# Deformable-convolution tap pipeline: single-accumulator corner sum in three rotating buffers, offset convolution spread over the taps

A Trainium2 kernel in raw Bass, reviewed for correctness before it was run.

## The reference

~~~python
import numpy as np
import jax
import jax.numpy as jnp
def _softmax(x, axis=-1):
    return jax.nn.softmax(x, axis=axis)
def _gelu(x):
    return jax.nn.gelu(x, approximate=True)
def _silu(x):
    return jax.nn.silu(x)
def _sigmoid(x):
    return jax.nn.sigmoid(x)
def _layernorm(x, axis=-1, eps=1e-05):
    m = jnp.mean(x, axis=axis, keepdims=True)
    v = jnp.var(x, axis=axis, keepdims=True)
    return (x - m) / jnp.sqrt(v + eps)
def _scatter_add(tgt, idx, src, axis=0):
    return tgt.at[idx].add(src)
def _segment_sum(src, seg, n):
    return jax.ops.segment_sum(src, seg, n)
kernel_name = 'mk_conv_preact_d2_conv_nchw256_r2_2fc7af'
def setup_inputs(seed: int=0):
    np.random.seed(seed)
    _w = jnp.asarray
    def _rec_inputs():
        import jax
        import jax.numpy as jnp
        _gk = jax.random.key(seed)
        x = 1.648e-05 + 1 * jax.random.normal(jax.random.fold_in(_gk, 1), (4, 128, 48, 48), jnp.float32)
        return x
    x = _rec_inputs()
    def _L0_conv_setup():
        import jax, jax.numpy as jnp
        import numpy as np
        from jax import lax
        B, CHI, CHO, H, W = (4, 128, 128, 48, 48)
        K = 9
        BN_EPS = 1e-05
        def _bilinear_gather(img, py, px):
            Hin, Win = (img.shape[1], img.shape[2])
            y0 = jnp.floor(py)
            x0 = jnp.floor(px)
            ly = py - y0
            lx = px - x0
            y0i = y0.astype(jnp.int32)
            x0i = x0.astype(jnp.int32)
            def corner(yi, xi, wgt):
                valid = (yi >= 0) & (yi < Hin) & (xi >= 0) & (xi < Win)
                yc = jnp.clip(yi, 0, Hin - 1)
                xc = jnp.clip(xi, 0, Win - 1)
                v = img[:, yc, xc]
                return v * (wgt * valid.astype(wgt.dtype))[None]
            return corner(y0i, x0i, (1 - ly) * (1 - lx)) + corner(y0i, x0i + 1, (1 - ly) * lx) + corner(y0i + 1, x0i, ly * (1 - lx)) + corner(y0i + 1, x0i + 1, ly * lx)
        def _forward(x, w_offset, b_offset, w_conv, b_conv, gamma, beta):
            om = lax.conv_general_dilated(x, w_offset, window_strides=(1, 1), padding=((1, 1), (1, 1)), dimension_numbers=('NCHW', 'OIHW', 'NCHW'))
            om = om + b_offset[None, :, None, None]
            dy = om[:, 0:2 * K:2]
            dx = om[:, 1:2 * K:2]
            mask = jax.nn.sigmoid(om[:, 2 * K:])
            ky, kx = jnp.meshgrid(jnp.arange(3), jnp.arange(3), indexing='ij')
            ky = ky.reshape(K).astype(x.dtype)
            kx = kx.reshape(K).astype(x.dtype)
            hh = jnp.arange(x.shape[2], dtype=x.dtype)
            ww = jnp.arange(x.shape[3], dtype=x.dtype)
            py = dy + (hh[None, :, None] + ky[:, None, None] - 1.0)[None]
            px = dx + (ww[None, None, :] + kx[:, None, None] - 1.0)[None]
            cols = jax.vmap(_bilinear_gather)(x, py, px)
            cols = cols * mask[:, None]
            wk = w_conv.reshape(w_conv.shape[0], w_conv.shape[1], K)
            out = jnp.einsum('bckhw,ock->bohw', cols, wk) + b_conv[None, :, None, None]
            mu = out.mean(axis=(0, 2, 3))
            var = out.var(axis=(0, 2, 3))
            xh = (out - mu[None, :, None, None]) * lax.rsqrt(var + BN_EPS)[None, :, None, None]
            y = gamma[None, :, None, None] * xh + beta[None, :, None, None]
            return jax.nn.relu(y)
        key = jax.random.key(seed)
        k1, k2, k3 = jax.random.split(key, 3)
        x = jax.random.normal(k1, (B, CHI, H, W), dtype=jnp.float32)
        w_offset = jax.random.normal(k2, (3 * K, CHI, 3, 3), dtype=jnp.float32) * 0.01
        b_offset = jnp.zeros((3 * K,), dtype=jnp.float32)
        fan_in = CHI * K
        w_conv = jax.random.normal(k3, (CHO, CHI, 3, 3), dtype=jnp.float32) / np.sqrt(fan_in)
        b_conv = jnp.zeros((CHO,), dtype=jnp.float32)
        gamma = jnp.ones((CHO,), dtype=jnp.float32)
        beta = jnp.zeros((CHO,), dtype=jnp.float32)
        return {'x': x, 'w_offset': w_offset, 'b_offset': b_offset, 'w_conv': w_conv, 'b_conv': b_conv, 'gamma': gamma, 'beta': beta}
    _L0_conv_all = _L0_conv_setup()
    _L0_conv_in = {k: v for k, v in _L0_conv_all.items() if k in ('w_offset', 'b_offset', 'w_conv', 'b_conv', 'gamma', 'beta')}
    del _L0_conv_all
    def _L1_conv_setup():
        import jax, jax.numpy as jnp
        import numpy as np
        STRIDE = (1, 1)
        PADDING = ((1, 1), (1, 1))
        DILATION = (1, 1)
        GROUPS = 1
        key = jax.random.key(seed)
        k1, k2, k3 = jax.random.split(key, 3)
        N, C_in, H, W = (32, 128, 32, 32)
        C_out, kH, kW = (128, 3, 3)
        x = jax.random.normal(k1, (N, C_in, H, W), dtype=jnp.float32)
        fan_in = C_in * kH * kW
        weight = jax.random.normal(k2, (C_out, C_in, kH, kW), dtype=jnp.float32) / np.sqrt(fan_in)
        bias = jax.random.normal(k3, (C_out,), dtype=jnp.float32) * 0.01
        return {'x': x, 'weight': weight, 'bias': bias}
    _L1_conv_all = _L1_conv_setup()
    _L1_conv_in = {k: v for k, v in _L1_conv_all.items() if k in ('weight', 'bias')}
    del _L1_conv_all
    return {'x': x, 'L0_conv_w_offset': _L0_conv_in['w_offset'], 'L0_conv_b_offset': _L0_conv_in['b_offset'], 'L0_conv_w_conv': _L0_conv_in['w_conv'], 'L0_conv_b_conv': _L0_conv_in['b_conv'], 'L0_conv_gamma': _L0_conv_in['gamma'], 'L0_conv_beta': _L0_conv_in['beta'], 'L1_conv_weight': _L1_conv_in['weight'], 'L1_conv_bias': _L1_conv_in['bias']}
def reference(x, L0_conv_w_offset, L0_conv_b_offset, L0_conv_w_conv, L0_conv_b_conv, L0_conv_gamma, L0_conv_beta, L1_conv_weight, L1_conv_bias):
    import jax
    import jax.numpy as jnp
    def _L0_conv_ref(x, w_offset, b_offset, w_conv, b_conv, gamma, beta):
        import jax, jax.numpy as jnp
        import numpy as np
        from jax import lax
        B, CHI, CHO, H, W = (4, 128, 128, 48, 48)
        K = 9
        BN_EPS = 1e-05
        def _bilinear_gather(img, py, px):
            Hin, Win = (img.shape[1], img.shape[2])
            y0 = jnp.floor(py)
            x0 = jnp.floor(px)
            ly = py - y0
            lx = px - x0
            y0i = y0.astype(jnp.int32)
            x0i = x0.astype(jnp.int32)
            def corner(yi, xi, wgt):
                valid = (yi >= 0) & (yi < Hin) & (xi >= 0) & (xi < Win)
                yc = jnp.clip(yi, 0, Hin - 1)
                xc = jnp.clip(xi, 0, Win - 1)
                v = img[:, yc, xc]
                return v * (wgt * valid.astype(wgt.dtype))[None]
            return corner(y0i, x0i, (1 - ly) * (1 - lx)) + corner(y0i, x0i + 1, (1 - ly) * lx) + corner(y0i + 1, x0i, ly * (1 - lx)) + corner(y0i + 1, x0i + 1, ly * lx)
        def _forward(x, w_offset, b_offset, w_conv, b_conv, gamma, beta):
            om = lax.conv_general_dilated(x, w_offset, window_strides=(1, 1), padding=((1, 1), (1, 1)), dimension_numbers=('NCHW', 'OIHW', 'NCHW'))
            om = om + b_offset[None, :, None, None]
            dy = om[:, 0:2 * K:2]
            dx = om[:, 1:2 * K:2]
            mask = jax.nn.sigmoid(om[:, 2 * K:])
            ky, kx = jnp.meshgrid(jnp.arange(3), jnp.arange(3), indexing='ij')
            ky = ky.reshape(K).astype(x.dtype)
            kx = kx.reshape(K).astype(x.dtype)
            hh = jnp.arange(x.shape[2], dtype=x.dtype)
            ww = jnp.arange(x.shape[3], dtype=x.dtype)
            py = dy + (hh[None, :, None] + ky[:, None, None] - 1.0)[None]
            px = dx + (ww[None, None, :] + kx[:, None, None] - 1.0)[None]
            cols = jax.vmap(_bilinear_gather)(x, py, px)
            cols = cols * mask[:, None]
            wk = w_conv.reshape(w_conv.shape[0], w_conv.shape[1], K)
            out = jnp.einsum('bckhw,ock->bohw', cols, wk) + b_conv[None, :, None, None]
            mu = out.mean(axis=(0, 2, 3))
            var = out.var(axis=(0, 2, 3))
            xh = (out - mu[None, :, None, None]) * lax.rsqrt(var + BN_EPS)[None, :, None, None]
            y = gamma[None, :, None, None] * xh + beta[None, :, None, None]
            return jax.nn.relu(y)
        return _forward(x, w_offset, b_offset, w_conv, b_conv, gamma, beta)
    def _L1_conv_ref(x, weight, bias):
        import jax, jax.numpy as jnp
        import numpy as np
        STRIDE = (1, 1)
        PADDING = ((1, 1), (1, 1))
        DILATION = (1, 1)
        GROUPS = 1
        y = jax.lax.conv_general_dilated(x, weight, window_strides=STRIDE, padding=PADDING, rhs_dilation=DILATION, dimension_numbers=('NCHW', 'OIHW', 'NCHW'), feature_group_count=GROUPS)
        return y + bias[None, :, None, None]
    def _gn(v, G=32, eps=1e-05):
        B_, C_, H_, W_ = v.shape
        g = v.reshape(B_, G, C_ // G, H_, W_)
        m = jnp.mean(g, axis=(2, 3, 4), keepdims=True)
        s = jnp.var(g, axis=(2, 3, 4), keepdims=True)
        return ((g - m) / jnp.sqrt(s + eps)).reshape(v.shape)
    def _ln_c(v, eps=1e-06):
        m = jnp.mean(v, axis=1, keepdims=True)
        s = jnp.var(v, axis=1, keepdims=True)
        return (v - m) / jnp.sqrt(s + eps)
    def _ln_t(v, eps=1e-05):
        m = jnp.mean(v, axis=-1, keepdims=True)
        s = jnp.var(v, axis=-1, keepdims=True)
        return (v - m) / jnp.sqrt(s + eps)
    def _to_tokens(v):
        B_, C_, H_, W_ = v.shape
        return v.reshape(B_, C_, H_ * W_).transpose(0, 2, 1)
    def _from_tokens(t, like):
        B_, C_, H_, W_ = like.shape
        return t.transpose(0, 2, 1).reshape(B_, C_, H_, W_)
    x = x + _L0_conv_ref(_gn(x), L0_conv_w_offset, L0_conv_b_offset, L0_conv_w_conv, L0_conv_b_conv, L0_conv_gamma, L0_conv_beta)
    x = x + _L1_conv_ref(_gn(x), L1_conv_weight, L1_conv_bias)
    return x
_drawn_inputs = setup_inputs
def setup_inputs(seed=0):
    import zlib
    import numpy as np
    out = dict(_drawn_inputs(seed))
    spreads = {'L0_conv_b_offset': (0.0, 0.1),
     'L0_conv_b_conv': (0.0, 0.8),
     'L0_conv_gamma': (1.0, 0.2),
     'L0_conv_beta': (0.0, 0.1)}
    factors = {'L1_conv_bias': 8.0}
    for name, (base, spread) in spreads.items():
        noise = np.random.default_rng([zlib.crc32(name.encode()), seed]).standard_normal(out[name].shape)
        drawn = base * np.exp(spread * noise) if base else spread * noise
        out[name] = jnp.asarray(drawn.astype(out[name].dtype))
    for name, factor in factors.items():
        out[name] = (out[name] * factor).astype(out[name].dtype)
    return out
~~~

## The kernel before

This version passed the check below.

~~~python
import concourse.bass as bass
from concourse import mybir
from contextlib import ExitStack
F32 = mybir.dt.float32
I32 = mybir.dt.int32
ALU = mybir.AluOpType
ACT = mybir.ActivationFunctionType
P = 128
B, H, W = 4, 48, 48
HW = H * W
TAPS = 9
PW = W + 2
TILES = 3
CP = TILES * P
ROWS = CP // W
CHUNKS = HW // CP
PAIRS = CHUNKS // 2
ALL = B * CHUNKS
GROUP = 4
EPS = 1e-5
TT = 20
TG = 4
LEAD = 64
TABLE = LEAD + TT * P
ROUND = 12582912.0
NEWTON = 3
RSTEPS = 3 + 3 * NEWTON
LERPS = 2 * TILES
def build(nc, x_d, woff_d, wconv_d, w1_d, boff_d, par_d, grid_d, out_d):
    tables = [nc.dram_tensor(f"corner_table{b}", [TABLE, 4 * P], F32, kind="Internal").ap() for b in range(B)]
    with ExitStack() as ctx:
        def sb(name, shape, dt=F32):
            return ctx.enter_context(nc.sbuf_tensor(name, shape, dt))
        def ps(name):
            return ctx.enter_context(nc.psum_tensor(name, [P, 512], F32))
        def sem(name):
            return ctx.enter_context(nc.semaphore(name))
        x = sb("x", [P, B * HW])
        o = sb("o", [P, B * HW])
        xn = sb("xn", [P, B * PW, PW])
        xt = sb("xt", [P, 52 * PW])
        tok = sb("tok", [P, TT, P])
        g = sb("g", [P, TAPS, TILES, 4, P])
        acc = sb("acc", [P, 2, TILES, 2, P])
        cols = sb("cols", [P, 2, CP])
        woff = sb("woff", [P, TAPS, 27])
        wconv = sb("wconv", [P, TAPS, P])
        w1 = tok[:, 0:TAPS, :]
        boff = sb("boff", [27, 1])
        par = sb("par", [P, 5])
        grid = sb("grid", [P, CHUNKS, TILES, 18])
        ident = sb("ident", [P, P])
        gavg = sb("gavg", [P, P])
        om = sb("om", [27, CP])
        mask = sb("mask", [P, TILES, 9])
        pos = sb("pos", [P, TILES, 18])
        low = sb("low", [P, TILES, 18])
        frac = sb("frac", [P, TILES, 18])
        rest = sb("rest", [P, TILES, 18])
        my = sb("my", [P, 2, TILES, 9])
        idxf = sb("idxf", [P, TILES, 9])
        idx = sb("idx", [P, 2, TILES, 9], I32)
        wt = sb("wt", [P, 2, 4, TILES, 9])
        bst = sb("bst", [P, CHUNKS, 6])
        mv = sb("mv", [P, 2])
        dev = sb("dev", [P, 2])
        gn = sb("gn", [P, 2 * B, 2])
        ost = sb("ost", [P, ALL, 6])
        omv = sb("omv", [P, 2])
        rq = sb("rq", [P, 3])
        bna = sb("bna", [P, 4])
        OM, OT, TP0, TP1, CO0, CO1, PT0, PT1 = (ps(n) for n in ("OM", "OT", "TP0", "TP1", "CO0", "CO1", "PT0", "PT1"))
        TP, CO, PT = (TP0, TP1), (CO0, CO1), (PT0, PT1)
        ST = OT[:, 500:502]
        x0a_in, x0b_in, xr_in, wo_in, wc_in, w1_in, gr_in = (sem(n) for n in ("x0a_in", "x0b_in", "xr_in", "wo_in", "wc_in", "w1_in", "gr_in"))
        consts = sem("consts")
        st = sem("st")
        dv = sem("dv")
        gm_done = sem("gm_done")
        gn_ready = sem("gn_ready")
        mvr = sem("mvr")
        xt_ready = sem("xt_ready")
        xn_ready = sem("xn_ready")
        tok_turned = sem("tok_turned")
        tok_ready = sem("tok_ready")
        ends = sem("ends")
        tabled = sem("tabled")
        om_ready = sem("om_ready")
        om_copied = sem("om_copied")
        om_turned = sem("om_turned")
        mask_ready = sem("mask_ready")
        idx_ready = sem("idx_ready")
        gathered = [sem(f"gathered{k}") for k in range(TAPS)]
        scaled = sem("scaled")
        lerped = sem("lerped")
        turned = sem("turned")
        copied = sem("copied")
        conved = sem("conved")
        out_copied = sem("out_copied")
        granted = sem("granted")
        passed = sem("passed")
        ix = sem("ix")
        rs = sem("rs")
        ostat = sem("ostat")
        warm = sem("warm")
        bn_ready = sem("bn_ready")
        relued = sem("relued")
        summed = sem("summed")
        normed = sem("normed")
        conv1 = sem("conv1")
        fin = sem("fin")
        stored = sem("stored")
        block = ctx.enter_context(nc.Block())
        def interior(t, row, rows):
            return t[:, bass.ds(row, rows), 1:1 + W]
        def gn_of(n, i):
            return gn[:, bass.ds(n, 1), i]
        def rows_of(t, start, n):
            return t[:, bass.ds(start, n)].rearrange("p (r w) -> p r w", w=W)
        def alone(eng):
            eng.sem_inc(passed, 1)
        @block.sync
        def _(sp):
            sp.sem_inc(scaled, TAPS * LERPS)
            sp.sem_inc(lerped, TAPS * LERPS)
            sp.sem_inc(turned, TAPS)
            sp.sem_inc(copied, TAPS)
            sp.sem_inc(conved, TAPS)
            sp.sem_inc(out_copied, 2)
            sp.sem_inc(fin, 2)
            sp.sem_inc(granted, 1)
            sp.dma_start(x[:, 0:HW // 2], x_d[:, 0, 0:HW // 2]).then_inc(x0a_in, 16)
            sp.dma_start(x[:, HW // 2:HW], x_d[:, 0, HW // 2:]).then_inc(x0b_in, 16)
            sp.dma_start(woff[:], woff_d).then_inc(wo_in, 16)
            sp.dma_start(boff[:], boff_d).then_inc(wo_in, 16)
            sp.dma_start(grid[:], grid_d).then_inc(gr_in, 16)
            sp.dma_start(x[:, HW:].rearrange("p (b n) -> p b n", b=B - 1), x_d[:, 1:B]).then_inc(xr_in, 16)
            sp.dma_start(wconv[:], wconv_d).then_inc(wc_in, 16)
            sp.dma_start(par[:], par_d).then_inc(wc_in, 16)
            sp.wait_ge(consts, 11)
            zeros = acc[0:LEAD].rearrange("p a t h c -> p (a t h c)")[:, 0:4 * P]
            for b in range(B):
                sp.dma_start(tables[b][0:LEAD], zeros).then_inc(ends, 16)
                sp.dma_start(tables[b][TABLE - LEAD:TABLE], zeros).then_inc(ends, 16)
            sp.wait_ge(ends, 2 * B * 16)
            for b in range(B):
                for j in range(TT // TG):
                    sp.wait_ge(tok_ready, b * (TT // TG) + (j + 1))
                    for q in range(4):
                        shift = PW * (q // 2) + q % 2
                        row = LEAD + j * TG * P - shift
                        dst = tables[b][row:row + TG * P, q * P:(q + 1) * P]
                        sp.dma_start(dst.rearrange("(t p) c -> p t c", p=P), tok[:, j * TG:(j + 1) * TG, :]).then_inc(tabled, 16)
            sp.wait_ge(tabled, B * 16 * TT)
            sp.dma_start(w1, w1_d).then_inc(w1_in, 16)
            with sp.Fori(0, B * PAIRS) as i:
                sp.wait_ge(fin, 2 * i + 4)
                sp.dma_start(out_d[:, bass.ds(i * (2 * CP), 2 * CP)], x[:, bass.ds(i * (2 * CP), 2 * CP)]).then_inc(stored, 16)
            sp.wait_ge(stored, 16 * B * PAIRS)
        @block.gpsimd
        def _(pl):
            xn4 = xn[:].rearrange("p (b r) w -> p b r w", b=B)
            xt3 = xt[:].rearrange("p (r w) -> p r w", w=PW)
            pl.memset(xt3[:, 0:1], 0.0).then_inc(consts, 1)
            pl.memset(xt3[:, 1 + H:], 0.0).then_inc(consts, 1)
            pl.memset(xt3[:, 1:1 + H, 0:PW:PW - 1], 0.0).then_inc(consts, 1)
            pl.memset(xn4[:, :, 0:PW:PW - 1, :], 0.0).then_inc(consts, 1)
            pl.memset(xn4[:, :, 1:1 + H, 0:PW:PW - 1], 0.0).then_inc(consts, 1)
            pl.memset(acc[:], 0.0).then_inc(consts, 1)
            pl.memset(ident[:], 0.0).then_inc(consts, 1)
            pl.memset(gavg[:], 1.0 / GROUP).then_inc(consts, 1)
            pl.wait_ge(consts, 8)
            pl.affine_select(out=ident[:], in_=ident[:], compare_op=ALU.not_equal, fill=1.0, base=0,
                             pattern=[[-1, P]], channel_multiplier=1).then_inc(consts, 1)
            gv = gavg[:].rearrange("p (a b) -> p a b", b=GROUP)
            pl.affine_select(out=gv, in_=gv, compare_op=ALU.is_ge, fill=0.0, base=0,
                             pattern=[[-GROUP, P // GROUP], [0, GROUP]], channel_multiplier=1).then_inc(consts, 1)
            pl.wait_ge(consts, 10)
            pl.affine_select(out=gv, in_=gv, compare_op=ALU.is_ge, fill=0.0, base=GROUP - 1,
                             pattern=[[GROUP, P // GROUP], [0, GROUP]], channel_multiplier=-1).then_inc(consts, 1)
            for b in range(B):
                pl.wait_ge(tabled, (b + 1) * (16 * TT))
                with pl.Fori(0, PAIRS) as i:
                    for par2 in range(2):
                        c = 2 * i + (b * CHUNKS + par2)
                        pl.wait_ge(idx_ready, c + 1)
                        for k in range(TAPS):
                            pl.wait_ge(lerped, c * (TAPS * LERPS) + (k + 1) * LERPS)
                            alone(pl)
                            for t in range(TILES):
                                pl.indirect_dma_start(
                                    out=g[:, k, t].rearrange("p q c -> p (q c)"), out_offset=None, in_=tables[b],
                                    in_offset=bass.IndirectOffsetOnAxis(ap=idx[:, par2, t, k:k + 1], axis=0),
                                ).then_inc(gathered[k], 16)
        @block.tensor
        def _(pe):
            def group_stats(n):
                pe.wait_ge(mvr, 2 * n + 1)
                nc.tensor.matmul(ST[:, 0:1], gavg[:], mv[:, 0:1], start=True, stop=True).then_inc(gm_done, 1)
                pe.wait_ge(mvr, 2 * n + 2)
                nc.tensor.matmul(ST[:, 1:2], gavg[:], dev[:, 1:2], start=True, stop=True).then_inc(gm_done, 1)
            def turn_image(b):
                pe.wait_ge(xt_ready, b + 1)
                for j in range(TT // TG):
                    if j >= 2:
                        pe.wait_ge(tok_ready, b * (TT // TG) + (j - 1))
                    for t in range(TG):
                        n = (j * TG + t) * P
                        last = nc.tensor.transpose(PT[j % 2][:, t * P:(t + 1) * P], xt[:, n:n + P], ident[:])
                    last.then_inc(tok_turned, 1)
            def offset_conv(row):
                for k in range(TAPS):
                    last = nc.tensor.matmul(OM[0:27, 0:CP], woff[:, k, :],
                                            xn[:, bass.ds(row + k // 3, ROWS), k % 3:k % 3 + W],
                                            start=(k == 0), stop=(k == TAPS - 1))
                last.then_inc(om_ready, 1)
            def turn_offsets(n):
                pe.wait_ge(om_copied, n + 1)
                alone(pe)
                for t in range(TILES):
                    last = nc.tensor.transpose(OT[:, 32 * t:32 * t + 27], om[:, t * P:(t + 1) * P], ident[0:27, 0:27])
                last.then_inc(om_turned, 1)
            def conv_tap(c, k, par2):
                pe.wait_ge(copied, c * TAPS + (TAPS + k + 1))
                nc.tensor.matmul(CO[par2][:, 0:CP], wconv[:, k, :], cols[:, (par2 + k) % 2, :],
                                 start=(k == 0), stop=(k == TAPS - 1)).then_inc(conved, 1)
            def chunk(c, par2, row, ahead):
                if ahead:
                    offset_conv(row)
                pe.wait_ge(out_copied, c + 1)
                for k in range(TAPS):
                    pe.wait_ge(lerped, c * (TAPS * LERPS) + (TAPS * LERPS + (k + 1) * LERPS))
                    pe.wait_ge(copied, c * TAPS + (TAPS + k - 1))
                    for t in range(TILES):
                        for h in range(2):
                            last = nc.tensor.matmul(TP[(par2 + k) % 2][:, t * P:(t + 1) * P], acc[:, (par2 + k) % 2, t, h, :], ident[:],
                                                    start=(h == 0), stop=(h == 1))
                    last.then_inc(turned, 1)
                    if ahead and k == 1:
                        turn_offsets(c + 1)
                    if k:
                        conv_tap(c, k - 1, par2)
                conv_tap(c, TAPS - 1, par2)
            pe.wait_ge(consts, 11)
            group_stats(0)
            turn_image(0)
            pe.wait_ge(wo_in, 32)
            pe.wait_ge(xn_ready, 1)
            offset_conv(0)
            turn_offsets(0)
            with pe.Fori(1, B) as b:
                group_stats(b)
            pe.wait_ge(wc_in, 32)
            pe.wait_ge(granted, 1)
            with pe.Fori(0, B - 1) as b:
                turn_image(b + 1)
                pe.wait_ge(xn_ready, b + 2)
                alone(pe)
                with pe.Fori(0, PAIRS - 1) as i:
                    c = b * CHUNKS + 2 * i
                    chunk(c, 0, b * PW + i * (2 * ROWS) + ROWS, True)
                    chunk(c + 1, 1, b * PW + i * (2 * ROWS) + 2 * ROWS, True)
                c = b * CHUNKS + (CHUNKS - 2)
                chunk(c, 0, b * PW + (CHUNKS - 1) * ROWS, True)
                chunk(c + 1, 1, (b + 1) * PW, True)
            with pe.Fori(0, PAIRS - 1) as i:
                c = 2 * i + (B - 1) * CHUNKS
                chunk(c, 0, i * (2 * ROWS) + ((B - 1) * PW + ROWS), True)
                chunk(c + 1, 1, i * (2 * ROWS) + ((B - 1) * PW + 2 * ROWS), True)
            chunk(ALL - 2, 0, (B - 1) * PW + (CHUNKS - 1) * ROWS, True)
            chunk(ALL - 1, 1, None, False)
            def layer1_chunk(c, par2, row, normed_chunks):
                pe.wait_ge(normed, normed_chunks)
                pe.wait_ge(fin, c + 1)
                for k in range(TAPS):
                    last = nc.tensor.matmul(CO[par2][:, 0:CP], w1[:, k, :],
                                            xn[:, bass.ds(row + k // 3, ROWS), k % 3:k % 3 + W],
                                            start=(k == 0), stop=(k == TAPS - 1))
                last.then_inc(conv1, 1)
            def layer1(b, ahead):
                c = b * CHUNKS
                layer1_chunk(c, 0, b * PW, c + 2)
                layer1_chunk(c + 1, 1, b * PW + ROWS, c + 3)
                if ahead:
                    group_stats(b + (B + 1))
                with pe.Fori(1, PAIRS - 1) as i:
                    c = b * CHUNKS + 2 * i
                    layer1_chunk(c, 0, b * PW + i * (2 * ROWS), c + 2)
                    layer1_chunk(c + 1, 1, b * PW + i * (2 * ROWS) + ROWS, c + 3)
                layer1_chunk(b * CHUNKS + CHUNKS - 2, 0, b * PW + (CHUNKS - 2) * ROWS, b * CHUNKS + CHUNKS)
                layer1_chunk(b * CHUNKS + CHUNKS - 1, 1, b * PW + (CHUNKS - 1) * ROWS, b * CHUNKS + CHUNKS)
            pe.wait_ge(w1_in, 16)
            group_stats(B)
            with pe.Fori(0, B - 1) as b:
                layer1(b, True)
            layer1(B - 1, False)
        @block.scalar
        def _(act):
            def norm_xn(b):
                act.wait_ge(gn_ready, b + 1)
                nc.scalar.activation(interior(xn, b * PW + 1, H), rows_of(x, b * HW, HW), ACT.Identity,
                                     scale=gn_of(b, 0), bias=gn_of(b, 1)).then_inc(xn_ready, 1)
            def copy_tok(b):
                act.wait_ge(tabled, b * (16 * TT))
                copy_tok_banks(b)
            def copy_tok_banks(b):
                for j in range(TT // TG):
                    act.wait_ge(tok_turned, b * (TT // TG) + (j + 1))
                    nc.scalar.activation(tok[:, j * TG:(j + 1) * TG, :].rearrange("p t c -> p (t c)"), PT[j % 2][:], ACT.Copy).then_inc(tok_ready, 1)
            def copy_offsets(n):
                act.wait_ge(om_ready, n + 1)
                nc.scalar.activation(om[:], OM[0:27, 0:CP], ACT.Identity, bias=boff[:]).then_inc(om_copied, 1)
            def masks(n):
                act.wait_ge(om_turned, n + 1)
                nc.scalar.activation(mask[:], OT[:, 0:96].rearrange("p (t n) -> p t n", n=32)[:, :, 18:27], ACT.Sigmoid).then_inc(mask_ready, 1)
            def copy_cols(c, k, par2):
                act.wait_ge(turned, c * TAPS + (TAPS + k + 1))
                act.wait_ge(conved, c * TAPS + (TAPS + k - 1))
                nc.scalar.activation(cols[:, (par2 + k) % 2, :], TP[(par2 + k) % 2][:, 0:CP], ACT.Copy).then_inc(copied, 1)
            def chunk(c, par2, ahead):
                act.wait_ge(idx_ready, c + 1)
                for k in range(TAPS):
                    act.wait_ge(gathered[k], c * (16 * TILES) + 16 * TILES)
                    act.wait_ge(turned, c * TAPS + (TAPS + k - 1))
                    for t in range(TILES):
                        for h in range(2):
                            nc.scalar.activation(acc[:, (par2 + k) % 2, t, h, :], g[:, k, t, 2 * h, :], ACT.Copy,
                                                 scale=wt[:, par2, 2 * h, t, k:k + 1]).then_inc(scaled, 1)
                    if k:
                        copy_cols(c, k - 1, par2)
                    if ahead and k == 0:
                        copy_offsets(c + 1)
                    if ahead and k == 2:
                        masks(c + 1)
                copy_cols(c, TAPS - 1, par2)
                act.wait_ge(conved, c * TAPS + 2 * TAPS)
                nc.scalar.activation(o[:, bass.ds(c * CP, CP)], CO[par2][:, 0:CP], ACT.Identity, bias=par[:, 0:1]).then_inc(out_copied, 1)
            act.wait_ge(consts, 11)
            nc.scalar.activation(mask[:], acc[:, 0, :, 0, 0:9], ACT.Sigmoid).then_inc(warm, 1)
            act.wait_ge(x0b_in, 16)
            norm_xn(0)
            copy_tok_banks(0)
            act.wait_ge(wo_in, 32)
            copy_offsets(0)
            masks(0)
            act.wait_ge(granted, 1)
            act.wait_ge(wc_in, 32)
            act.wait_ge(xr_in, 16)
            with act.Fori(0, B - 1) as b:
                norm_xn(b + 1)
                copy_tok(b + 1)
                with act.Fori(0, PAIRS) as i:
                    chunk(b * CHUNKS + 2 * i, 0, True)
                    chunk(b * CHUNKS + 2 * i + 1, 1, True)
            with act.Fori(0, PAIRS - 1) as i:
                chunk(2 * i + (B - 1) * CHUNKS, 0, True)
                chunk(2 * i + ((B - 1) * CHUNKS + 1), 1, True)
            chunk(ALL - 2, 0, True)
            chunk(ALL - 1, 1, False)
            act.wait_ge(bn_ready, 1)
            with act.Fori(0, B) as b:
                with act.Fori(0, CHUNKS) as j:
                    s = b * HW + j * CP
                    nc.scalar.activation(o[:, bass.ds(s, CP)], o[:, bass.ds(s, CP)], ACT.Relu, scale=bna[:, 0:1], bias=bna[:, 1:2]).then_inc(relued, 1)
                act.wait_ge(gn_ready, b + (B + 1))
                with act.Fori(0, CHUNKS) as j:
                    nc.scalar.activation(interior(xn, b * PW + j * ROWS + 1, ROWS), rows_of(x, b * HW + j * CP, CP), ACT.Identity,
                                         scale=gn_of(b + B, 0), bias=gn_of(b + B, 1)).then_inc(normed, 1)
        @block.vector
        def _(dve):
            def rsqrt(n, out, var):
                done = [0]
                def step(ins):
                    done[0] += 1
                    ins.then_inc(rs, 1)
                    dve.wait_ge(rs, n * RSTEPS + done[0])
                v, y, t = rq[:, 0:1], rq[:, 1:2], rq[:, 2:3]
                step(nc.vector.tensor_scalar(v, var, EPS, None, ALU.add))
                step(nc.vector.tensor_scalar(t.bitcast(I32), v.bitcast(I32), 1, None, ALU.arith_shift_right))
                step(nc.vector.tensor_scalar(y.bitcast(I32), t.bitcast(I32), -1.0, float(0x5F3759DF), ALU.mult, ALU.add))
                for i in range(NEWTON):
                    step(nc.vector.tensor_tensor(t, y, y, ALU.mult))
                    step(nc.vector.scalar_tensor_tensor(t, t, -0.5, v, ALU.mult, ALU.mult))
                    step(nc.vector.scalar_tensor_tensor(out if i == NEWTON - 1 else y, t, 1.5, y, ALU.add, ALU.mult))
            def group_norm(n, s0, nr):
                dve.wait_ge(st, s0)
                alone(dve)
                nc.vector.bn_aggr(mv[:], bst[:].rearrange("p a b -> p (a b)")).then_inc(mvr, 1)
                dve.wait_ge(gm_done, 2 * n + 1)
                dve.wait_ge(mvr, 2 * n + 1)
                nc.vector.tensor_tensor(dev[:, 0:1], mv[:, 0:1], ST[:, 0:1], ALU.subtract).then_inc(dv, 1)
                dve.wait_ge(dv, n + 1)
                nc.vector.scalar_tensor_tensor(dev[:, 1:2], dev[:, 0:1], dev[:, 0:1], mv[:, 1:2], ALU.mult, ALU.add).then_inc(mvr, 1)
                dve.wait_ge(gm_done, 2 * n + 2)
                rsqrt(nr, gn_of(n, 0), ST[:, 1:2])
                nc.vector.scalar_tensor_tensor(gn_of(n, 1), ST[:, 0:1], -1.0, gn_of(n, 0), ALU.mult, ALU.mult).then_inc(gn_ready, 1)
            def statistics(b):
                s0 = b * CHUNKS
                for j in range(CHUNKS):
                    if isinstance(b, int) and j == CHUNKS // 2:
                        dve.wait_ge(x0b_in, 16)
                    nc.vector.bn_stats(bst[:, j, :], x[:, bass.ds(b * HW + j * CP, CP)]).then_inc(st, 1)
                group_norm(b, s0 + CHUNKS, b)
            def norm_xt(b):
                dve.wait_ge(gn_ready, b + 1)
                nc.vector.tensor_scalar(xt[:].rearrange("p (r w) -> p r w", w=PW)[:, 1:1 + H, 1:1 + W], rows_of(x, b * HW, HW),
                                        gn_of(b, 0), gn_of(b, 1), ALU.mult, ALU.add).then_inc(xt_ready, 1)
            STEPS = 14
            def indices(n, b, j, par2):
                done = [0]
                def step(ins):
                    done[0] += 1
                    ins.then_inc(ix, 1)
                    dve.wait_ge(ix, n * STEPS + done[0])
                dve.wait_ge(mask_ready, n + 1)
                ot = OT[:, 0:96].rearrange("p (t n) -> p t n", n=32)
                step(nc.vector.tensor_tensor(pos[:], ot[:, :, 0:18], grid[:, j] if isinstance(j, int) else grid[:, bass.ds(j, 1)].rearrange("p a t n -> p (a t) n"), ALU.add))
                step(nc.vector.tensor_scalar(pos[:], pos[:], -1.0, float(H), ALU.max, ALU.min))
                step(nc.vector.tensor_scalar(low[:], pos[:], -0.5, ROUND, ALU.add, ALU.add))
                step(nc.vector.tensor_scalar(low[:], low[:], -ROUND, -1.0, ALU.add, ALU.max))
                step(nc.vector.tensor_scalar(low[:], low[:], float(H - 1), None, ALU.min))
                step(nc.vector.tensor_tensor(frac[:], pos[:], low[:], ALU.subtract))
                step(nc.vector.tensor_scalar(rest[:], frac[:], -1.0, 1.0, ALU.mult, ALU.add))
                step(nc.vector.scalar_tensor_tensor(idxf[:], low[:, :, 0:9], float(PW), low[:, :, 9:18], ALU.mult, ALU.add))
                nc.vector.tensor_scalar(idx[:, par2], idxf[:], float(LEAD + PW + 1), None, ALU.add).then_inc(ix, 1)
                done[0] += 1
                nc.vector.tensor_tensor(my[:, 0], mask[:], rest[:, :, 0:9], ALU.mult).then_inc(ix, 1)
                done[0] += 1
                step(nc.vector.tensor_tensor(my[:, 1], mask[:], frac[:, :, 0:9], ALU.mult))
                for q in range(4):
                    last = nc.vector.tensor_tensor(wt[:, par2, q], my[:, q // 2], (frac if q % 2 else rest)[:, :, 9:18], ALU.mult)
                    if q < 3:
                        last.then_inc(ix, 1)
                        done[0] += 1
                last.then_inc(idx_ready, 1)
                assert done[0] == STEPS
            def chunk(c, par2, nb, nj, ahead):
                dve.wait_ge(idx_ready, c + 1)
                for k in range(TAPS):
                    dve.wait_ge(gathered[k], c * (16 * TILES) + 16 * TILES)
                    for t in range(TILES):
                        for h in range(2):
                            dve.wait_ge(scaled, c * (TAPS * LERPS) + (TAPS * LERPS + k * LERPS + 2 * t + h + 1))
                            a = acc[:, (par2 + k) % 2, t, h, :]
                            nc.vector.scalar_tensor_tensor(a, g[:, k, t, 2 * h + 1, :], wt[:, par2, 2 * h + 1, t, k:k + 1], a,
                                                           ALU.mult, ALU.add).then_inc(lerped, 1)
                    if ahead and k == 2:
                        indices(c + 1, nb, nj, 1 - par2)
                dve.wait_ge(out_copied, c + 3)
                nc.vector.bn_stats(ost[:, bass.ds(c, 1), :].rearrange("p a n -> p (a n)"), o[:, bass.ds(c * CP, CP)]).then_inc(ostat, 1)
            dve.wait_ge(x0a_in, 16)
            statistics(0)
            dve.wait_ge(consts, 11)
            norm_xt(0)
            dve.wait_ge(gr_in, 16)
            indices(0, 0, 0, 0)
            dve.wait_ge(xr_in, 16)
            with dve.Fori(1, B) as b:
                statistics(b)
            dve.wait_ge(granted, 1)
            with dve.Fori(0, B - 1) as b:
                dve.wait_ge(tok_turned, (b + 1) * (TT // TG))
                norm_xt(b + 1)
                with dve.Fori(0, PAIRS - 1) as i:
                    chunk(b * CHUNKS + 2 * i, 0, b, 2 * i + 1, True)
                    chunk(b * CHUNKS + 2 * i + 1, 1, b, 2 * i + 2, True)
                chunk(b * CHUNKS + (CHUNKS - 2), 0, b, CHUNKS - 1, True)
                chunk(b * CHUNKS + (CHUNKS - 1), 1, b + 1, 0, True)
            with dve.Fori(0, PAIRS - 1) as i:
                chunk(2 * i + (B - 1) * CHUNKS, 0, B - 1, 2 * i + 1, True)
                chunk(2 * i + ((B - 1) * CHUNKS + 1), 1, B - 1, 2 * i + 2, True)
            chunk(ALL - 2, 0, B - 1, CHUNKS - 1, True)
            chunk(ALL - 1, 1, None, None, False)
            dve.wait_ge(ostat, ALL)
            dve.wait_ge(wc_in, 32)
            nc.vector.bn_aggr(omv[:], ost[:].rearrange("p a b -> p (a b)")).then_inc(ostat, 1)
            dve.wait_ge(ostat, ALL + 1)
            rsqrt(B, bna[:, 2:3], omv[:, 1:2])
            dve.wait_ge(rs, (B + 1) * RSTEPS)
            nc.vector.tensor_tensor(bna[:, 0:1], bna[:, 2:3], par[:, 1:2], ALU.mult).then_inc(ostat, 1)
            dve.wait_ge(ostat, ALL + 2)
            nc.vector.tensor_tensor(bna[:, 2:3], omv[:, 0:1], bna[:, 0:1], ALU.mult).then_inc(ostat, 1)
            dve.wait_ge(ostat, ALL + 3)
            nc.vector.tensor_tensor(bna[:, 1:2], par[:, 2:3], bna[:, 2:3], ALU.subtract).then_inc(bn_ready, 1)
            def residual(b):
                s0 = b * CHUNKS + B * CHUNKS
                with dve.Fori(0, CHUNKS) as j:
                    n = b * CHUNKS + j
                    dve.wait_ge(relued, n + 1)
                    xs = x[:, bass.ds(n * CP, CP)]
                    nc.vector.tensor_tensor(xs, xs, o[:, bass.ds(n * CP, CP)], ALU.add).then_inc(summed, 1)
                    dve.wait_ge(summed, n + 1)
                    nc.vector.bn_stats(bst[:, bass.ds(j, 1), :].rearrange("p a n -> p (a n)"), xs).then_inc(st, 1)
                group_norm(b + B, s0 + CHUNKS, b + (B + 1))
            def finish(b):
                with dve.Fori(0, PAIRS) as i:
                    for par2 in range(2):
                        c = b * CHUNKS + 2 * i + par2
                        dve.wait_ge(conv1, c + 1)
                        xs = x[:, bass.ds(c * CP, CP)]
                        nc.vector.scalar_tensor_tensor(xs, CO[par2][:, 0:CP], par[:, 3:4], xs, ALU.add, ALU.add).then_inc(fin, 1)
            residual(0)
            with dve.Fori(0, B - 1) as b:
                dve.wait_ge(normed, (b + 1) * CHUNKS)
                alone(dve)
                residual(b + 1)
                finish(b)
            finish(B - 1)
_LAYOUT = "weights with input channels first; offsets as 9 dy, 9 dx, 9 mask rows"
def kernel(x, L0_conv_w_offset, L0_conv_b_offset, L0_conv_w_conv, L0_conv_b_conv, L0_conv_gamma, L0_conv_beta,
           L1_conv_weight, L1_conv_bias):
    import numpy as np
    import concourse.bacc as bacc
    from concourse.bass_utils import run_bass_kernel_spmd as run
    def taps_first(w):
        return np.ascontiguousarray(np.transpose(w, (1, 2, 3, 0))).reshape(P, TAPS, w.shape[0])
    order = [2 * k for k in range(9)] + [2 * k + 1 for k in range(9)] + list(range(18, 27))
    n = np.arange(HW).reshape(CHUNKS * TILES, P).T
    k = np.arange(TAPS)
    gy = (n // W)[:, :, None] + (k // 3 - 1)[None, None, :]
    gx = (n % W)[:, :, None] + (k % 3 - 1)[None, None, :]
    grid = np.concatenate([gy, gx], axis=2).astype(np.float32).reshape(P, CHUNKS, TILES, 18)
    arrays = {
        "x_dram": np.ascontiguousarray(np.transpose(np.asarray(x), (1, 0, 2, 3))).reshape(P, B, HW),
        "woff_dram": taps_first(np.asarray(L0_conv_w_offset)[order]),
        "wconv_dram": taps_first(np.asarray(L0_conv_w_conv)),
        "w1_dram": taps_first(np.asarray(L1_conv_weight)),
        "boff_dram": np.ascontiguousarray(np.asarray(L0_conv_b_offset)[order]).reshape(27, 1),
        "par_dram": np.ascontiguousarray(np.stack([np.asarray(v) for v in (
            L0_conv_b_conv, L0_conv_gamma, L0_conv_beta, L1_conv_bias, L1_conv_bias)], axis=1)),
        "grid_dram": grid,
    }
    nc = bacc.Bacc("TRN2", target_bir_lowering=False, num_devices=1)
    aps = [nc.dram_tensor(name, a.shape, F32, kind="ExternalInput").ap() for name, a in arrays.items()]
    out = nc.dram_tensor("out_dram", (P, B * HW), F32, kind="ExternalOutput").ap()
    build(nc, *aps, out)
    r = run(nc, [arrays], core_ids=[0])
    y = r.results[0]["out_dram"].reshape(P, B, H, W)
    return np.ascontiguousarray(np.transpose(y, (1, 0, 2, 3)))
~~~

## The change

The four bilinear corners of a tap are now summed into one accumulator. ScalarE scales corner 0, VectorE adds corners 1 to 3 in place, and TensorE does one plain transpose per tile instead of two accumulating identity matmuls. The accumulator rotates through three buffers by tap index, so ScalarE may start a tap before the tap two back has been transposed. The next chunk's offset convolution is issued three taps at a time between the transposes, and the steps that depend on it move to taps 3 and 4.

~~~diff
--- before.py
+++ after.py
@@ -24,9 +24,9 @@
 TABLE = LEAD + TT * P
 ROUND = 12582912.0
 NEWTON = 3
 RSTEPS = 3 + 3 * NEWTON
-LERPS = 2 * TILES
+LERPS = 3 * TILES
 def build(nc, x_d, woff_d, wconv_d, w1_d, boff_d, par_d, grid_d, out_d):
     tables = [nc.dram_tensor(f"corner_table{b}", [TABLE, 4 * P], F32, kind="Internal").ap() for b in range(B)]
     with ExitStack() as ctx:
         def sb(name, shape, dt=F32):
@@ -40,9 +40,9 @@
         xn = sb("xn", [P, B * PW, PW])
         xt = sb("xt", [P, 52 * PW])
         tok = sb("tok", [P, TT, P])
         g = sb("g", [P, TAPS, TILES, 4, P])
-        acc = sb("acc", [P, 2, TILES, 2, P])
+        acc = sb("acc", [P, 3, TILES, P])
         cols = sb("cols", [P, 2, CP])
         woff = sb("woff", [P, TAPS, 27])
         wconv = sb("wconv", [P, TAPS, P])
         w1 = tok[:, 0:TAPS, :]
@@ -120,9 +120,9 @@
         def alone(eng):
             eng.sem_inc(passed, 1)
         @block.sync
         def _(sp):
-            sp.sem_inc(scaled, TAPS * LERPS)
+            sp.sem_inc(scaled, TAPS * TILES)
             sp.sem_inc(lerped, TAPS * LERPS)
             sp.sem_inc(turned, TAPS)
             sp.sem_inc(copied, TAPS)
             sp.sem_inc(conved, TAPS)
@@ -137,9 +137,9 @@
             sp.dma_start(x[:, HW:].rearrange("p (b n) -> p b n", b=B - 1), x_d[:, 1:B]).then_inc(xr_in, 16)
             sp.dma_start(wconv[:], wconv_d).then_inc(wc_in, 16)
             sp.dma_start(par[:], par_d).then_inc(wc_in, 16)
             sp.wait_ge(consts, 11)
-            zeros = acc[0:LEAD].rearrange("p a t h c -> p (a t h c)")[:, 0:4 * P]
+            zeros = acc[0:LEAD].rearrange("p a t c -> p (a t c)")[:, 0:4 * P]
             for b in range(B):
                 sp.dma_start(tables[b][0:LEAD], zeros).then_inc(ends, 16)
                 sp.dma_start(tables[b][TABLE - LEAD:TABLE], zeros).then_inc(ends, 16)
             sp.wait_ge(ends, 2 * B * 16)
@@ -207,14 +207,15 @@
                     for t in range(TG):
                         n = (j * TG + t) * P
                         last = nc.tensor.transpose(PT[j % 2][:, t * P:(t + 1) * P], xt[:, n:n + P], ident[:])
                     last.then_inc(tok_turned, 1)
-            def offset_conv(row):
-                for k in range(TAPS):
+            def offset_conv(row, taps=range(TAPS)):
+                for k in taps:
                     last = nc.tensor.matmul(OM[0:27, 0:CP], woff[:, k, :],
                                             xn[:, bass.ds(row + k // 3, ROWS), k % 3:k % 3 + W],
                                             start=(k == 0), stop=(k == TAPS - 1))
-                last.then_inc(om_ready, 1)
+                if taps[-1] == TAPS - 1:
+                    last.then_inc(om_ready, 1)
             def turn_offsets(n):
                 pe.wait_ge(om_copied, n + 1)
                 alone(pe)
                 for t in range(TILES):
@@ -224,20 +225,18 @@
                 pe.wait_ge(copied, c * TAPS + (TAPS + k + 1))
                 nc.tensor.matmul(CO[par2][:, 0:CP], wconv[:, k, :], cols[:, (par2 + k) % 2, :],
                                  start=(k == 0), stop=(k == TAPS - 1)).then_inc(conved, 1)
             def chunk(c, par2, row, ahead):
-                if ahead:
-                    offset_conv(row)
                 pe.wait_ge(out_copied, c + 1)
                 for k in range(TAPS):
                     pe.wait_ge(lerped, c * (TAPS * LERPS) + (TAPS * LERPS + (k + 1) * LERPS))
                     pe.wait_ge(copied, c * TAPS + (TAPS + k - 1))
                     for t in range(TILES):
-                        for h in range(2):
-                            last = nc.tensor.matmul(TP[(par2 + k) % 2][:, t * P:(t + 1) * P], acc[:, (par2 + k) % 2, t, h, :], ident[:],
-                                                    start=(h == 0), stop=(h == 1))
+                        last = nc.tensor.transpose(TP[(par2 + k) % 2][:, t * P:(t + 1) * P], acc[:, k % 3, t, :], ident[:])
                     last.then_inc(turned, 1)
-                    if ahead and k == 1:
+                    if ahead and k < 3:
+                        offset_conv(row, range(3 * k, 3 * k + 3))
+                    if ahead and k == 3:
                         turn_offsets(c + 1)
                     if k:
                         conv_tap(c, k - 1, par2)
                 conv_tap(c, TAPS - 1, par2)
@@ -320,24 +319,23 @@
             def chunk(c, par2, ahead):
                 act.wait_ge(idx_ready, c + 1)
                 for k in range(TAPS):
                     act.wait_ge(gathered[k], c * (16 * TILES) + 16 * TILES)
-                    act.wait_ge(turned, c * TAPS + (TAPS + k - 1))
+                    act.wait_ge(turned, c * TAPS + (TAPS + k - 2))
                     for t in range(TILES):
-                        for h in range(2):
-                            nc.scalar.activation(acc[:, (par2 + k) % 2, t, h, :], g[:, k, t, 2 * h, :], ACT.Copy,
-                                                 scale=wt[:, par2, 2 * h, t, k:k + 1]).then_inc(scaled, 1)
+                        nc.scalar.activation(acc[:, k % 3, t, :], g[:, k, t, 0, :], ACT.Copy,
+                                             scale=wt[:, par2, 0, t, k:k + 1]).then_inc(scaled, 1)
                     if k:
                         copy_cols(c, k - 1, par2)
-                    if ahead and k == 0:
+                    if ahead and k == 3:
                         copy_offsets(c + 1)
-                    if ahead and k == 2:
+                    if ahead and k == 4:
                         masks(c + 1)
                 copy_cols(c, TAPS - 1, par2)
                 act.wait_ge(conved, c * TAPS + 2 * TAPS)
                 nc.scalar.activation(o[:, bass.ds(c * CP, CP)], CO[par2][:, 0:CP], ACT.Identity, bias=par[:, 0:1]).then_inc(out_copied, 1)
             act.wait_ge(consts, 11)
-            nc.scalar.activation(mask[:], acc[:, 0, :, 0, 0:9], ACT.Sigmoid).then_inc(warm, 1)
+            nc.scalar.activation(mask[:], acc[:, 0, :, 0:9], ACT.Sigmoid).then_inc(warm, 1)
             act.wait_ge(x0b_in, 16)
             norm_xn(0)
             copy_tok_banks(0)
             act.wait_ge(wo_in, 32)
@@ -437,15 +435,18 @@
             def chunk(c, par2, nb, nj, ahead):
                 dve.wait_ge(idx_ready, c + 1)
                 for k in range(TAPS):
                     dve.wait_ge(gathered[k], c * (16 * TILES) + 16 * TILES)
-                    for t in range(TILES):
-                        for h in range(2):
-                            dve.wait_ge(scaled, c * (TAPS * LERPS) + (TAPS * LERPS + k * LERPS + 2 * t + h + 1))
-                            a = acc[:, (par2 + k) % 2, t, h, :]
-                            nc.vector.scalar_tensor_tensor(a, g[:, k, t, 2 * h + 1, :], wt[:, par2, 2 * h + 1, t, k:k + 1], a,
+                    for q in range(1, 4):
+                        for t in range(TILES):
+                            if q == 1:
+                                dve.wait_ge(scaled, c * (TAPS * TILES) + (TAPS * TILES + k * TILES + t + 1))
+                            else:
+                                dve.wait_ge(lerped, c * (TAPS * LERPS) + (TAPS * LERPS + k * LERPS + (q - 2) * TILES + t + 1))
+                            a = acc[:, k % 3, t, :]
+                            nc.vector.scalar_tensor_tensor(a, g[:, k, t, q, :], wt[:, par2, q, t, k:k + 1], a,
                                                            ALU.mult, ALU.add).then_inc(lerped, 1)
-                    if ahead and k == 2:
+                    if ahead and k == 4:
                         indices(c + 1, nb, nj, 1 - par2)
                 dve.wait_ge(out_copied, c + 3)
                 nc.vector.bn_stats(ost[:, bass.ds(c, 1), :].rearrange("p a n -> p (a n)"), o[:, bass.ds(c * CP, CP)]).then_inc(ostat, 1)
             dve.wait_ge(x0a_in, 16)
~~~

## The check

The check is the build for the chip, then a run in the instruction-level simulator with its race detector on. The run must end, and the outputs must be finite and agree with the reference within bounds. The ways it can end:

A. it passes
B. a data race: two accesses to the same memory (SBUF, PSUM or DRAM) that nothing orders, a PSUM bank conflict among them
C. a semaphore race: a wait that different increments can meet, or an increment or clear that is not ordered with a wait and can change what the wait sees
D. deadlock or hang: instructions wait on each other for ever, whether the build finds the cycle, the simulator stops, or the run times out
E. NaN or inf turns up in an output or on the way
F. wrong values: finite, but they differ from the reference by more than the check allows
G. a read of memory that was never written or still holds another tile's data, or an access out of bounds
H. the build refuses the kernel: no space, an operand or instruction that the hardware rules do not allow, or a check of the builder such as low-precision accumulation
I. the chip stops the program with an error

## The review, before the run

**Accumulator `acc[:, k % 3]`.** ScalarE writes it, VectorE updates it and TensorE reads it. Since 9 taps divide by 3, `k % 3` stays consistent across chunks.
- Before tap k, ScalarE waits `turned >= 9c + 9 + k - 2`. `turned` starts at 9, and tap j of chunk c brings it to 9c + 9 + j + 1. The wait is therefore the end of tap k-3, the previous user of that buffer.
- For k = 0 it asks 9c + 7, which is tap 6 of the previous chunk, and 6 % 3 = 0. Safe.

**`scaled`.** It is seeded with 27 and gains 3 per tap, 27 per chunk. VectorE waits `27c + 27 + 3k + t + 1` at q = 1. Exact.

**`lerped`.** LERPS is now 9, so the seed is 81 and each chunk adds 81.
- Within a tap the increments run q-major. For q = 2 the wait `(q - 2) * TILES + t + 1` gives t + 1, the q = 1 update of the same tile. For q = 3 it gives 3 + t + 1, the q = 2 update. Each same-engine read-after-write has its wait.
- TensorE waits for all 9 before it transposes.
- GpSimd waits `81c + 9(k+1)`, the previous chunk's tap k. Those nine include the q = 1 updates that waited on `scaled`, so ScalarE's reads of `g` are covered too.
- The final value is 81 × 25 = 2025. The seeds precede `granted`, which ScalarE, TensorE and VectorE await before these loops.

**Corner weights.** `g[..., q, :]` pairs with `wt[:, par2, q]` for all four q, and only the order of the sum changes. `indices(c + 1)` writes the other parity. Its last readers were in chunk c-1, which VectorE has finished, and ScalarE's reads of that parity are covered through `scaled`.

**Offset convolution (least trusted).** Taps 0–2, 3–5 and 6–8 are issued at k = 0, 1, 2. `start` is set only on tap 0, `stop` only on tap 8, and `om_ready` rises once. The OM group is now open while TP transposes and CO matmuls run. The Trainium skill's PSUM page limits a `first_mm` clear to its own bank and quadrants, and OM, TP and CO are separate banks, so no partial sum is lost. OM is free for reuse because `turn_offsets` waited on `om_copied` in the previous chunk.

**Deadlock at taps 3 and 4.**
- ScalarE step 3 scales tap 3, then `copy_cols(c, 2)` needs TensorE's tap 2 and conv tap 0. Both precede TensorE's step 3. It then needs `om_ready`, given at TensorE step 2 before that step's `conv_tap`.
- TensorE step 3 transposes tap 3, then waits `om_copied`, which ScalarE step 3 gives without needing anything later from TensorE.
- ScalarE step 4 needs tap 3 turned, conv tap 1 and `om_turned`, all reachable. VectorE finishes tap 4 before it waits on `mask_ready`. No cycle.

**OT, `om` and `mask` reuse.** OT is rewritten only after `lerped` from the current chunk, which follows the previous `indices`. `om` is rewritten after `om_turned`. `mask` is rewritten after ScalarE has seen `idx_ready >= c + 1`.

**TP and `cols`.** The parity scheme is unchanged: `copied >= 9c + 9 + k - 1` covers tap k-2. Three fp32 transposes fill columns 0–383, exactly what `copy_cols` reads, in the same form that `turn_image` uses.

**Shapes.** `acc` has 1152 columns, so the 512-column `zeros` view fits. The warm-up input `acc[:, 0, :, 0:9]` is [128, 3, 9], matching `mask`. The table-edge DMAs finish reading `acc` before any gather, hence before ScalarE rewrites it. SBUF use shrinks.

**`xn`.** The next image's first rows are read later than before, still after `xn_ready >= b + 2`. Layer 1 rewrites `xn` only after ScalarE has seen the last `om_ready`. With `ahead` false the `None` row is never used.

**Build.** One more register-valued wait base on VectorE is a small risk. A register-valued wait on VectorE's own semaphore already exists in `ix` and `summed`.

Chances: A 89%, B 3%, C 2%, D 2%, E 0.5%, F 1.5%, G 0.5%, H 1.3%, I 0.2%.

Forecast: A

## The result

The version passed the check.

## Which parts matter

Each of these was run through the same check:

- the change without its part at lines 44 to 124 (from `acc = sb("acc", [P, 2, TILES, 2, P])`) of the kernel before: was refused by the build ("ValueError: Input dims and shape must have the same length. input_dims = [["p"], ["a"], ["t"], ["c"]], input_shape = [64, 2, 3, 2, 128] /   line 537, in kernel: build(nc, *aps, out) /   line 122, in build: @block.sync")
- the change without its part at lines 235 to 333 (from `for h in range(2):`) of the kernel before: was refused by the build ("IndexError: too many indices for AP: access pattern is 4-dimensional, but 5 were indexed /   line 538, in kernel: build(nc, *aps, out) /   line 195, in build: @block.tensor")
- the change without its part at lines 339 to 447 (from `nc.scalar.activation(mask[:], acc[:, 0, :, 0, 0:9], ACT.Sigmoid).then_`) of the kernel before: was refused by the build ("IndexError: too many indices for AP: access pattern is 4-dimensional, but 5 were indexed /   line 534, in kernel: build(nc, *aps, out) /   line 296, in build: @block.scalar")

## Why

The version passed the build, the simulator and the race detector. The ordering below is counted from the code and the pass agrees with it. None of the slips named was run.

**Three rotating accumulators.** ScalarE writes `acc[:, k % 3, t, :]` after `act.wait_ge(turned, c * TAPS + (TAPS + k - 2))`. With the seed of 9, that value is reached when tap k-3 has been transposed, and tap k-3 is the buffer's previous user. Across a chunk boundary, tap 0 asks for the previous chunk's tap 6, and 6 % 3 is 0.

This wait is not the only order. Before ScalarE scales tap k, its own `copy_cols` of tap k-2 has already waited for that tap's transposes, and `copy_cols(c, TAPS - 1, par2)` waits for tap 8 at the end of each chunk. The wait on `turned` is therefore implied, and ScalarE does not in fact start a tap before the tap two back has been transposed.

With the old phase, `(par2 + k) % 3`, a parity-1 chunk would start on buffer 1, last used by tap 7 of the chunk before, while this wait names only tap 6. The overwrite would still be ordered, but by `copy_cols` of tap 8 and not by the wait written for it.

**Two different step counts.** `scaled` now moves by 3 per tap and 27 per chunk, and `lerped` by 9 and 81. The seeds are `sp.sem_inc(scaled, TAPS * TILES)` and `sp.sem_inc(lerped, TAPS * LERPS)`, and the waits use the same units. A `scaled` seed left at `TAPS * LERPS` would be 81 instead of 27, so each of VectorE's waits on `scaled` would be met 54 scalings too early.

**In-place sum on one engine.** Corners 2 and 3 read what VectorE wrote just before. The wait with `(q - 2) * TILES + t + 1` names the same tile's previous corner. TensorE waits for all nine updates, then transposes. GpSimd refills `g[:, k]` only after the same nine. The q = 1 updates among them follow ScalarE's reads through `scaled`.

**Offset convolution split over taps 0 to 2.** `om_ready` rises once, in TensorE's step 2. The OM sum stays open while other matmuls run, but those write TP and CO, which are other banks. The Trainium skill's PSUM page confines a starting matmul's clearing of written-bits to its own bank and quadrants.

**Moving the dependent steps.** ScalarE scales tap 3 before `copy_offsets(c + 1)`, so TensorE's step 2 never needs anything behind that wait. Had the copy stayed at k == 0, the wait would sit before ScalarE's scaling of taps 1 and 2. TensorE gives `om_ready` only after its tap-2 transposes, which need VectorE's tap 2, which needs that scaling. That is a cycle.

`indices` left at k == 2 would also hang. VectorE would wait for the mask before doing tap 3. ScalarE's `masks` comes after `copy_cols` of tap 3 and needs `om_turned`, and both need TensorE's tap-3 transposes, which need VectorE's tap 3.

**Numerics.** The same four products are added, in another order, in fp32. The outputs stayed within bounds.

**What the runs do not settle.** All three versions with a part left out were refused by the build on the rank of `acc`: once in the `rearrange` of `zeros`, twice as "access pattern is 4-dimensional, but 5 were indexed". They show that those edits must go together with the new shape. They never reached the new waits, the seeds or the moved steps, so no run isolates these, and none shows whether the change is faster.

## On a chip

No chip run is shown, so the real engine timing is open. The fp32 transposes into TP and the interleaved OM sum also depend on PSUM's written-bits, and the Trainium skill's PSUM page says a mistake there gives wrong numbers with no error. The code gives no reason to expect one: OM, TP and CO are separate banks, and fp32 transposes into PT and OT were in the earlier version too, although that one is shown passing only in the simulator.

## The review in hindsight

The forecast was right. The deciding steps were the semaphore arithmetic and the trace of taps 3 and 4. The review found that `turned >= 9c + 9 + k - 2` is "the end of tap k-3, the previous user of that buffer". It also showed that ScalarE's waits for the offset steps need nothing behind them in ScalarE's own order. It named the open OM sum as least trusted and closed it by bank.

One gap is real but small. For the buffers that `indices(c + 1)` rewrites, the review treats the weights only: "Its last readers were in chunk c-1, which VectorE has finished". `idx` is read by GpSimd's gathers, not by VectorE. What closes it is that VectorE waited on every `gathered[k]` of chunk c-1 before that point. The conclusion does not change.

## What to carry to other kernels

When a buffer goes from two copies to three, work out again which earlier step each reuse wait names, and check the index at the boundary of the outer loop as well as inside it. When the work per step changes, recount the seed, the increments per trip and every wait of each semaphore in its own unit. When a producer is moved later in one engine's order, walk each consumer's wait and see that nothing the producer needs stands behind it. A build error over a buffer's rank, with a part left out, shows that shapes go together; it says nothing about the synchronisation.
